# A change to a kernel

A Trainium2 kernel in Tile. Each change is traced through the code before it is run; then its result is given, and at the end why.

## The inputs

From the reference program:

~~~python
kernel_name = 'mk_conv_preact_d4_conv_nchw256_9e8b74'
~~~

The reference program's inputs, by name, type and shape:

~~~text
x: float32 [3, 256, 48, 48]
L0_conv_cv1_w: float32 [256, 256]
L0_conv_cv1_g: float32 [256]
L0_conv_cv1_b: float32 [256]
L0_conv_cv1_m: float32 [256]
L0_conv_cv1_v: float32 [256]
L0_conv_n1_g: float32 [2, 128]
L0_conv_n1_b: float32 [2, 128]
L0_conv_qkv_w: float32 [2, 384, 128]
L0_conv_qkv_b: float32 [2, 384]
L0_conv_proj_w: float32 [2, 128, 128]
L0_conv_proj_b: float32 [2, 128]
L0_conv_n2_g: float32 [2, 128]
L0_conv_n2_b: float32 [2, 128]
L0_conv_f1_w: float32 [2, 256, 128]
L0_conv_f1_b: float32 [2, 256]
L0_conv_f2_w: float32 [2, 128, 256]
L0_conv_f2_b: float32 [2, 128]
L0_conv_cv2_w: float32 [256, 512]
L0_conv_cv2_g: float32 [256]
L0_conv_cv2_b: float32 [256]
L0_conv_cv2_m: float32 [256]
L0_conv_cv2_v: float32 [256]
L1_conv_routing_ws: float32 [256, 8]
L1_conv_weight: float32 [8, 256, 256, 3, 3]
L2_conv_weight: float32 [256, 256, 3, 3]
L2_conv_bias: float32 [256]
L3_conv_norm_w: float32 [256]
L3_conv_norm_b: float32 [256]
L3_conv_in_proj_w: float32 [1024, 256]
L3_conv_conv_w: float32 [512, 1, 4]
L3_conv_conv_b: float32 [512]
L3_conv_x_proj_w: float32 [48, 512]
L3_conv_dt_proj_w: float32 [512, 16]
L3_conv_dt_proj_b: float32 [512]
L3_conv_A_log: float32 [512, 16]
L3_conv_D_param: float32 [512]
L3_conv_out_proj_w: float32 [256, 512]
~~~

## The kernel

This version passes the check below. Parts that the changes do not touch are left out, as marked.

~~~python
import numpy as np
from contextlib import ExitStack
import concourse.bass as bass
import concourse.tile as tile
from concourse import mybir
from concourse.masks import make_identity
from concourse._compat import with_exitstack
F32 = mybir.dt.float32
I32 = mybir.dt.int32
AF = mybir.ActivationFunctionType
ALU = mybir.AluOpType
AX = mybir.AxisListType
# ... lines 13 to 22 left out
CH = 384
# ... lines 24 to 84 left out
):
# ... lines 86 to 96 left out
        at = VEC_AT[name] + i
# ... lines 98 to 131 left out
    def norm_steps(views, mat, psum, tag, stats=None, known=None):
        n = len(views)
        mv = known
        if known is None:
            mv = small.tile([P, 2, 2], F32, name="mv")
        for i, view in enumerate(views if known is None else ()):
            if stats is None:
# ... lines 139 to 253 left out
        at = (0 if h == 0 else HR + 1) * PW
# ... lines 255 to 302 left out
    with ExitStack() as l0:
# ... lines 304 to 436 left out
        with ExitStack() as p2:
# ... lines 438 to 444 left out
            for i in range(NB):
# ... lines 446 to 502 left out
                def attention(kts):
# ... lines 504 to 535 left out
                    def sum_strip(old, src, z):
                        at = z * P % old.n
                        for h in range(HEADS):
                            nc.tensor.matmul(
                                old.den[h * HD : (h + 1) * HD, at : at + P], ones[:, :HD],
                                src[:, h, z * P : (z + 1) * P],
                                start=src is old.p and z == 0, stop=src is old.part and z == 3,
# ... lines 543 to 570 left out
                    def normalise(old):
# ... lines 572 to 613 left out
                    def plan_of(at):
# ... lines 615 to 619 left out
                        after_short = old is not None and old.groups < NT
                        last = at == len(jobs) - 1
                        if old:
# ... lines 623 to 628 left out
                            if not short:
                                put(15, normalise, old)
                        if after_short:
                            put(4, normalise, known[at - 2])
# ... lines 633 to 682 left out
                    for at, job in enumerate(jobs):
# ... lines 684 to 687 left out
                        for group in range(k.groups):
# ... lines 689 to 699 left out
                            if (g, c, group) in asides:
                                got = next(asides[g, c, group], None)
                                if got is not None:
# ... lines 703 to 729 left out
                    for z in waiting:
                        done = known[z]
                        normalise(done)
# ... lines 733 to 736 left out
                def attend_exact(g, kt):
                    for nt in range(NT):
                        q = queries(g, nt * P, P)
                        acc = psa.tile([P, 512], F32, name="acc")
                        for h in range(HEADS):
# ... lines 742 to 767 left out
                            for m0 in range(0, NT, 4):
                                k = min(4, NT - m0)
                                pt = one().rearrange("p (j n) -> p j n", j=4)
                                for j in range(k):
                                    nc.tensor.transpose(
                                        pt[:, j, :], pr[:, (m0 + j) * P : (m0 + j + 1) * P], ident
# ... lines 774 to 776 left out
                                for j in range(k):
                                    nc.tensor.matmul(
                                        acc[r, :P],
                                        vt[:, m0 + j, g * P + h * HD : g * P + (h + 1) * HD],
                                        ptb[:, j, :], start=m0 + j == 0, stop=m0 + j == NT - 1,
# ... lines 782 to 819 left out
                if i + 1 < NB:
                    next_wn, next_qkb = {}, {}
                    held = None
                    for b in ORDER:
                        for c in range(NCH):
                            f = hidden(b, c)
                            if held is not None:
# ... lines 827 to 863 left out
        def concatenated(b, c, yc, xc):
# ... lines 865 to 876 left out
            both = xs[b][:, :, c * CH : (c + 1) * CH]
            nc.gpsimd.tensor_tensor(both, both, xc, ALU.add)
# ... lines 879 to 896 left out
        for n, b in enumerate(ORDER):
            held = None
            for c in range(NCH):
                f = hidden(b, c)
                if held is not None:
# ... lines 902 to 938 left out
        at = 0
# ... lines 940 to 949 left out
    def w3_rooms():
        block = upools[0].tile([P, 6, 3, CT, 256], F32, name="u")
        block = block.rearrange("p a b c d -> p (a b c d)")
        w3v.update(divide(
            block, ("w3sb", P, (NW3,)), ("winx", P, (CT, DI * P)), ("taps", P, (DI, DCONV, P)), ("convc", P, (DI * DCONV,)),
            ("amat", P, (DI * DS,)), ("rep", P, (4, 32)), ("less", P, (2, P)), ("zero", P, (8,)),
            ("xn0", P, (CT, XH)), ("xn1", P, (CT, XH)), ("xi", P, (3, XH)),
            ("dtsb", DTR + 1, (DI * P,)),
        ))
        rooms["xn"] = [w3v["xn0"], w3v["xn1"]]
        pieces = [wst.tile([P, 3 * 256], F32, name="wconv") for _ in range(6)]
        halves = [t.rearrange("p (t n) -> p t n", t=2) for t in pieces]
        for name, got in zip(("xg", "sq", "ot"), (halves[:2], halves[2:3], halves[3:5])):
            rooms[name] = got
        rooms["dbc"] = [halves[5][:96, j, :] for j in range(2)]
    def w3_loads():
        nc.sync.dma_start(w3v["w3sb"], w3)
        nc.sync.dma_start(w3v["dtsb"], dtw)
        nc.sync.dma_start(w3v["winx"], w3x.rearrange("(t p) n -> p t n", p=P))
        nc.sync.dma_start(w3v["convc"], convw)
        nc.scalar.activation(w3v["amat"], v("A_log", 0, DI * DS), AF.Exp)
        nc.vector.tensor_scalar(w3v["amat"], w3v["amat"], -1.0, None, ALU.mult)
        for r in range(4):
            nc.vector.tensor_reduce(
                w3v["rep"][:, r, :], ident.rearrange("p (q d) -> p d q", d=32), AX.X, ALU.add
            )
        nc.vector.tensor_tensor(w3v["less"][:, 0, :], ident, mean2, ALU.subtract)
        nc.vector.tensor_scalar(w3v["less"][:, 1, :], mean2, -1.0, None, ALU.mult)
        nc.vector.memset(w3v["zero"], 0.0)
    def x2_rooms():
        block = xpools[2].tile([P, CT, N], F32, name="x2").rearrange("p a b -> p (a b)")
        for name, t in divide(
            block, ("u", P, (DI, CH)), ("dtu", P, (DI, CH)), ("dt", P, (DI, CH))
        ):
            rooms[name] = [t]
    def tap_matrices(m):
        for k in range(DCONV):
            at = m * DCONV + k
            nc.scalar.activation(
                w3v["taps"][:, m, k, :], ident, AF.Copy, scale=w3v["convc"][:, at : at + 1]
            )
    def x1_rooms():
        block = xpools[1].tile([P, CT, N], F32, name="x1").rearrange("p a b -> p (a b)")
        for name, t in divide(
            block, ("bc0", P, (4, CH)), ("bc1", P, (4, CH)), ("sz", P, (DI, CH))
        ):
            rooms[name] = [t]
    def w(name, at, n):
        a = W3_AT[name] + at
        return w3v["w3sb"][:, a : a + n]
    todo = [(b, c) for b in ORDER for c in range(NCH)]
    def fetch(at):
        k = chunks[at] = Chunk()
        k.at = at
        k.b, k.c = todo[at]
        k.before = chunks.get(at - 1)
        k.xg = room(k, "xg")
        nc.sync.dma_start(k.xg, xd[k.b][:, :, k.c * CH : (k.c + 1) * CH])
    class Chunk:
        pass
    whole = [psg.tile([P, 512], F32, name=f"ps_g{j}") for j in range(2)]
    bank = [t[:, :CH] for t in whole]
    def group_scale(k):
        sc, sh = norm3[k.b]
        for ct in range(CT):
            nc.scalar.activation(
                k.xg[:, ct, :], k.xg[:, ct, :], AF.Identity,
                bias=sh[:, ct : ct + 1], scale=sc[:, ct : ct + 1],
            )
    def less_mean(k):
        for to in range(CT):
            for ct in range(CT):
                nc.tensor.matmul(
                    bank[to], w3v["less"][:, int(to != ct), :], k.xg[:, ct, :],
                    start=ct == 0, stop=ct == CT - 1,
                )
    def square_mean(k):
        for ct in range(CT):
            nc.tensor.matmul(
                bank[1], mean2, k.sq[:, ct, :], start=ct == 0, stop=ct == CT - 1
            )
# ... lines 1031 to 1036 stand in the diff
        var = bank[1]
        nc.scalar.activation(var, var, AF.Ln, bias=epst)
        nc.scalar.activation(var, var, AF.Exp, scale=-0.5)
    def normalise(k):
        rs = bank[1].unsqueeze(1).broadcast_to([P, CT, CH])
        nc.vector.tensor_tensor(k.xg, k.xg, rs, ALU.mult)
    def tokens(k):
        xn = k.xn = room(k, "xn")
        if k.c == 0:
            nc.gpsimd.memset(xn[:, :, : DCONV - 1], 0.0)
        else:
            nc.scalar.copy(xn[:, :, : DCONV - 1], k.before.xn[:, :, CH:])
        for ct in range(CT):
            nc.scalar.activation(
                xn[:, ct, DCONV - 1 :], k.xg[:, ct, :], AF.Identity,
                bias=v("norm_b", ct), scale=v("norm_w", ct),
            )
    def project_x(k, m):
        for ct in range(CT):
            nc.tensor.matmul(
                whole[m % 2][:, :XH], w3v["winx"][:, ct, m * P : (m + 1) * P], k.xn[:, ct, :],
                start=ct == 0, stop=ct == CT - 1,
            )
    def take_x(k, m):
        nc.scalar.copy(w3v["xi"][:, m % 3, :], whole[m % 2][:, :XH])
    def taps(k, m):
        for tap in range(DCONV):
            nc.tensor.matmul(
                bank[m % 2], w3v["taps"][:, m, tap, :], w3v["xi"][:, m % 3, tap : tap + CH],
                start=tap == 0, stop=tap == DCONV - 1,
            )
    def take_u(k, m):
        if m == 0:
            k.u = room(k, "u")
        nc.scalar.activation(
            k.u[:, m, :], bank[m % 2], AF.Identity, bias=v("conv_b", m)
        )
    def silu(t):
        nc.scalar.activation(t, t, AF.Silu)
        exp_ln_tables()
    def project_u(k):
        for m in range(DI):
            nc.tensor.matmul(
                bank[0][:96], w("x", m * 96, 96), k.u[:, m, :],
                start=m == 0, stop=m == DI - 1,
            )
    def take_dbc(k):
        dbc = k.dbc = room(k, "dbc")
        nc.scalar.activation(
            dbc, bank[0][:96], AF.Identity, bias=ident[:96, DTR : DTR + 1]
        )
        bcd = dram.tile([2, DS, CH], F32, name="bcd")
        k.bc = []
        for j in range(2):
            nc.sync.dma_start(bcd[j], dbc[32 * (j + 1) : 32 * (j + 1) + DS, :])
            t = room(k, f"bc{j}")
            for i in range(4):
                src = bcd[j].rearrange("(g i) n -> i g n", i=4)[i : i + 1]
                nc.sync.dma_start(t[32 * i : 32 * i + 32], src.broadcast_to([32, 4, CH]))
            k.bc.append(t)
        k.dt = room(k, "dt")
        k.dtu = room(k, "dtu")
    def project_dt(k, m0):
        for j in range(2):
            m = m0 + j
            nc.tensor.matmul(
# ... lines 1103 to 1113 stand in the diff
            m, pdt = m0 + j, bank[j]
            nc.vector.scalar_tensor_tensor(pdt, pdt, 0.0, k.dt[:, m, :], ALU.max, ALU.add)
            nc.vector.tensor_tensor(k.dtu[:, m, :], pdt, k.u[:, m, :], ALU.mult)
    def keep_dt(k, m0):
        for j in range(2):
            nc.scalar.copy(k.dt[:, m0 + j, :], bank[j])
        if m0 == 0:
            k.dtd, k.dtud = {}, {}
        d = k.dtd[m0] = dram.tile([P, 2, CH], F32, name=f"dtd{m0}")
        nc.sync.dma_start(d, k.dt[:, m0 : m0 + 2, :])
        d = k.dtud[m0] = dram.tile([P // 2, 2, CH], F32, name=f"dtud{m0}")
        nc.sync.dma_start(d, k.dtu[P // 2 :, m0 : m0 + 2, :])
    def project_z(k, m, j):
        for ct in range(CT):
            nc.tensor.matmul(
                bank[j], w("in", ct * 512 + m * P, P), k.xn[:, ct, DCONV - 1 :],
                start=ct == 0, stop=ct == CT - 1,
            )
    def take_z(k, m, j):
        if m == 0:
            k.sz = room(k, "sz")
        nc.scalar.copy(k.sz[:, m, :], bank[j])
    def project_y(k, mo, lo=0, hi=DI):
        if lo == 0:
            nc.tensor.matmul(bank[mo], ident, k.ot[:, mo, :], start=True, stop=False)
        for m in range(lo, hi):
            nc.tensor.matmul(
                bank[mo], w("out", m * 256 + mo * P, P), k.sz[:, m, :],
                start=False, stop=m == DI - 1,
            )
    def residual(k):
        k.ot = room(k, "ot")
        nc.sync.dma_start(k.ot, xd[k.b][:, :, k.c * CH : (k.c + 1) * CH])
    def store(k, mo):
        nc.scalar.copy(k.ot[:, mo, :], bank[mo])
        nc.sync.dma_start(
            out[k.b, mo * P : (mo + 1) * P, k.c * CH : (k.c + 1) * CH], k.ot[:, mo, :]
# ... lines 1151 to 1163 stand in the diff
        (1, DONE, 1, lambda k: take_x(k, 1)),
        (1, DONE, 1, lambda k: taps(k, 0)),
        (1, LATE, 1, lambda k: taps(k, 1)),
        (2, DONE, 1, lambda k: take_u(k, 0)),
# ... lines 1168 to 1175 stand in the diff
        (5, MID, 1, lambda k: take_u(k, 3)),
        (7, LATE, 1, lambda k: silu(k.u)),
# ... lines 1178 to 1194 stand in the diff
        (7, PE_, -1, lambda k: project_y(k, 1)),
        (8, MID, -1, lambda k: store(k, 1)),
# ... lines 1197 to 1208 stand in the diff
            if (when, where) == (j, place) and 0 <= at + rel < len(todo):
                stage(chunks[at + rel])
    def early_preparation():
        while (2, 1) not in stored:
            yield
        fetch(0)
        x2_rooms()
        k = chunks[0]
        yield
        while 2 not in norm3:
            yield
        group_scale(k)
        yield
# ... lines 1222 to 1227 stand in the diff
        tap_matrices(1)
        yield
        inverse_root(k)
        yield
        normalise(k)
        tokens(k)
        fetch(1)
        yield
        for m0 in (0, 2):
            for m in (m0, m0 + 1):
                project_x(k, m)
            yield
            for m in (m0, m0 + 1):
                take_x(k, m)
            if m0 == 0:
                tap_matrices(2)
                tap_matrices(3)
            yield
            for m in (m0, m0 + 1):
                taps(k, m)
            yield
            take_u(k, m0)
            take_u(k, m0 + 1)
            if m0 == 0:
                yield
        nc.scalar.activation(k.u, k.u, AF.Silu)
        yield
# ... lines 1255 to 1260 stand in the diff
        k = chunks[0]
        while 1 not in norm3 or (1, 1) not in stored:
            yield
        x1_rooms()
        project_u(k)
        yield
        take_dbc(k)
        yield
# ... lines 1269 to 1275 stand in the diff
            keep_dt(k, m)
            yield
        for m in (0, 2):
            for j in range(2):
                project_z(k, m + j, j)
            yield
            for j in range(2):
                take_z(k, m + j, j)
            yield
    with ExitStack() as l1:
        upools[1] = l1.enter_context(tc.tile_pool(name="up1", bufs=1))
        tmp = l1.enter_context(tc.tile_pool(name="tmp", bufs=2))
        ps = l1.enter_context(tc.tile_pool(name="ps1", bufs=5, space=PSUM))
        pss = l1.enter_context(tc.tile_pool(name="ps1s", bufs=1, space=PSUM))
        def products(u, vt, m, i):
            pc = ps.tile([P, 512], F32, tag="c", name="ps_c")
            for ct in range(CT):
                for dy in range(3):
                    nc.tensor.matmul(
                        pc[:, :HN], u[:, i, dy, ct, m * P : (m + 1) * P],
                        vt[:, i, ct, dy * TW : dy * TW + HN],
                        start=ct == 0 and dy == 0, stop=ct == CT - 1 and dy == 2,
                    )
            between()
            return pc[:, :HN]
        def output(b, h, m, u, vt, bias):
            xj = xs[b][:, m, :].rearrange("p (j n) -> p j n", j=4)[:, :, h * HN : (h + 1) * HN]
            tt, stt = nc.vector.tensor_tensor, nc.vector.scalar_tensor_tensor
            sums = []
            for i, j in ((1, 3), (4, 5)):
                pa, pb = products(u, vt, m, i), products(u, vt, m, j)
                cb = tmp.tile([P, HN], F32, name="cb")
                nc.scalar.copy(cb, pb)
                add = tmp.tile([P, HN], F32, name=f"add{i}")
                tt(add, pa, cb, ALU.add)
                sub = tmp.tile([P, HN], F32, name=f"sub{i}")
                tt(sub, pa, cb, ALU.subtract)
                sums += [add, sub]
            p, q, r, s = sums
            for k, (minus, more, f) in enumerate(((p, r, 1.0), (q, s, 2.0), (p, r, 4.0), (q, s, 8.0))):
                if bias is None:
                    tt(xj[:, k], xj[:, k], minus, ALU.subtract)
                else:
                    stt(xj[:, k], xj[:, k], bias[:, m : m + 1], minus, ALU.add, ALU.subtract)
                stt(xj[:, k], more, f, xj[:, k], ALU.mult, ALU.add)
            for i, k, f in ((0, 0, 1.5), (2, 3, 6.0)):
                stt(xj[:, k], products(u, vt, m, i), f, xj[:, k], ALU.mult, ALU.add)
        units = [(layer, b) for layer in range(2) for b in ORDER]
        beside = {0: mixed(1, upools[1], True), 1: mixed(0, upools[0], True), 2: plain(upools[1])}
        halves = [(k, h) for k in range(len(units)) for h in range(2)]
        def moments(b):
            mv = small.tile([P, 2, 2], F32, name="mv")
            less = small.tile([P, CT], F32, name="lessm")
            waste = pad.tile([P, 4, CT * (HR + 2) * PW + 2], F32, name="xpad")
            waste = waste.rearrange("p j n -> p (j n)")[:, :N]
            for ct in range(CT):
                nc.scalar.activation(
                    waste, xs[b][:, ct, :], AF.Identity, scale=1.0 / N,
                    accum_out=mv[:, ct, 0:1],
                )
                nc.scalar.activation(
                    less[:, ct : ct + 1], mv[:, ct, 0:1], AF.Identity, scale=-1.0 / HW
                )
                nc.scalar.activation(
                    waste, xs[b][:, ct, :], AF.Square, bias=less[:, ct : ct + 1],
                    scale=1.0 / HW, accum_out=mv[:, ct, 1:2],
                )
            return mv
        def next_norm(layer, b):
            last = layer and b == ORDER[-1]
            known = None if last else moments(b)
            for _ in range(9):
                yield
            _, sc, sh = yield from group_norm_steps(b, pss, "s", known=known)
            if layer == 0:
                norms[b] = sixth(sc, sh)
            else:
                keep = const.tile([P, 2, CT], F32, name=f"norm3{b}")
                nc.vector.tensor_copy(keep[:, 0, :], sc)
                nc.vector.tensor_copy(keep[:, 1, :], sh)
# ... lines 1356 to 1386 left out
        for n, (k, h) in enumerate(halves):
# ... lines 1388 to 1394 left out
            for m in range(2):
# ... lines 1396 to 1398 left out
                if m == 0 and behind is not None:
# ... lines 1400 to 1415 left out
    with ExitStack() as l3:
# ... lines 1417 to 1549 left out
        for s, (at, m, h) in enumerate(steps):
            if m == 0 and h == 1 and at + 2 <= last:
                fetch(at + 2)
            for part in range(8):
# ... lines 1554 to 1563 left out
                if part % 4 == 0:
                    run(at, j, BEGIN)
                if part % 4 == 1:
                    run(at, j, MID)
                if part % 4 == 2:
                    run(at, j, DONE)
                if h == 1 and part == 7 and s >= 3:
                    gate(*steps[s - 3][:2])
                if part % 4 == 3:
                    run(at, j, LATE)
                if part == 3:
                    run(at, j, PE_)
# ... lines 1576 to 1579 left out
            run(at, 4 * m + 2 * h + 1, PE_)
# ... lines 1581 to 1596 left out
def keep_order(tc, listed, mark):
# ... lines 1598 to 1601 left out
    before = {}
    start = next(i for i in reversed(range(len(listed))) if listed[i] is mark)
# ... lines 1604 to 1617 left out
        before[e] = ins.name
# ... lines 1619 to 1686 left out
~~~

## The check

Each version is built for the chip and then run in the instruction-level simulator with its race detector on. The run must end, and the outputs must be finite and agree with the reference within bounds. A version can fail by a data race, a semaphore race, a deadlock, NaN or inf, wrong values, a read of memory that it has not written, or a refusal by the build. The simulator fills memory that was never written with NaN and refuses most reads of bytes that still belong to an earlier tile. Tile gives a tile its slot at its first write; tiles of one tag take their slots in the order in which the code first writes them, while other ready work may be reordered; a deadlock over slots is found when the kernel is built.

## Change 1, to the kernel above

~~~diff
--- before.py
+++ after.py
@@ -1031,6 +1031,7 @@
     def centre(k):
         for ct in range(CT):
             nc.scalar.copy(k.xg[:, ct, :], bank[ct])
+    def squares(k):
         k.sq = room(k, "sq")
         nc.scalar.activation(k.sq, k.xg, AF.Square)
     def inverse_root(k):
@@ -1103,11 +1104,14 @@
                 bank[j], w3v["dtsb"][:, m * P : (m + 1) * P], k.dbc[: DTR + 1, :],
                 start=True, stop=True,
             )
-    def softplus(k, m0):
-        both = k.dt[:, m0 : m0 + 2, :]
+    def take_abs(k, m0):
         for j in range(2):
             nc.scalar.activation(k.dt[:, m0 + j, :], bank[j], AF.Abs)
+    def exp_of(k, m0):
+        both = k.dt[:, m0 : m0 + 2, :]
         nc.scalar.activation(both, both, AF.Exp, scale=-1.0)
+    def log_of(k, m0):
+        both = k.dt[:, m0 : m0 + 2, :]
         nc.scalar.activation(both, both, AF.Ln, bias=1.0)
     def take_dt(k, m0):
         for j in range(2):
@@ -1151,13 +1155,6 @@
         )
     BEGIN, MID, DONE, LATE, PE_ = range(5)
     plan = [
-        (12, MID, 2, group_scale),
-        (12, PE_, 2, less_mean),
-        (13, LATE, 2, centre),
-        (13, PE_, 2, square_mean),
-        (14, MID, 2, inverse_root),
-        (15, MID, 2, normalise),
-        (15, LATE, 2, tokens),
         (0, PE_, 1, lambda k: project_x(k, 0)),
         (0, PE_, 1, lambda k: project_x(k, 1)),
         (1, MID, 1, lambda k: take_x(k, 0)),
@@ -1168,8 +1165,8 @@
         (2, DONE, 1, lambda k: project_x(k, 2)),
         (2, LATE, 1, lambda k: take_u(k, 1)),
         (2, LATE, 1, lambda k: project_x(k, 3)),
-        (3, LATE, 1, lambda k: take_x(k, 2)),
-        (3, LATE, 1, lambda k: taps(k, 2)),
+        (3, DONE, 1, lambda k: take_x(k, 2)),
+        (3, DONE, 1, lambda k: taps(k, 2)),
         (4, BEGIN, 1, lambda k: take_x(k, 3)),
         (4, BEGIN, 1, lambda k: taps(k, 3)),
         (4, DONE, 1, lambda k: take_u(k, 2)),
@@ -1178,17 +1175,27 @@
         (8, BEGIN, 1, project_u),
         (8, LATE, 1, take_dbc),
         (8, PE_, 1, lambda k: project_dt(k, 0)),
-        (9, LATE, 1, lambda k: softplus(k, 0)),
-        (10, DONE, 1, lambda k: take_dt(k, 0)),
-        (10, LATE, 1, lambda k: keep_dt(k, 0)),
-        (10, PE_, 1, lambda k: project_dt(k, 2)),
-        (11, LATE, 1, lambda k: softplus(k, 2)),
-        (12, MID, 1, lambda k: take_dt(k, 2)),
-        (12, DONE, 1, lambda k: keep_dt(k, 2)),
+        (9, MID, 1, lambda k: take_abs(k, 0)),
+        (9, DONE, 1, lambda k: exp_of(k, 0)),
+        (9, LATE, 1, lambda k: log_of(k, 0)),
+        (10, BEGIN, 1, lambda k: take_dt(k, 0)),
+        (10, MID, 1, lambda k: keep_dt(k, 0)),
+        (10, MID, 1, lambda k: project_dt(k, 2)),
+        (10, LATE, 1, lambda k: take_abs(k, 2)),
+        (11, BEGIN, 1, lambda k: exp_of(k, 2)),
+        (11, MID, 1, lambda k: log_of(k, 2)),
+        (11, LATE, 1, lambda k: take_dt(k, 2)),
+        (12, BEGIN, 1, lambda k: keep_dt(k, 2)),
+        (11, DONE, 2, group_scale),
+        (12, BEGIN, 2, less_mean),
+        (12, LATE, 2, centre),
+        (13, BEGIN, 2, squares),
+        (13, BEGIN, 2, square_mean),
+        (13, LATE, 2, inverse_root),
+        (14, MID, 2, normalise),
+        (14, LATE, 2, tokens),
     ]
     after = [
-        (0, MID, 0, lambda k: k.at and take_z(k, 2, 0)),
-        (0, MID, 0, lambda k: k.at and take_z(k, 3, 1)),
         (2, MID, -1, residual),
         (5, BEGIN, -1, lambda k: project_y(k, 0)),
         (6, MID, -1, lambda k: store(k, 0)),
@@ -1197,12 +1204,14 @@
     ]
     last_of_all = [(3, LATE, 0, lambda k: silu(k.sz))]
     gating = [
-        (13, PE_, 1, lambda k: project_z(k, 0, 0)),
-        (14, DONE, 1, lambda k: take_z(k, 0, 0)),
-        (14, PE_, 1, lambda k: project_z(k, 1, 0)),
-        (15, MID, 1, lambda k: take_z(k, 1, 0)),
-        (15, PE_, 1, lambda k: project_z(k, 2, 0)),
-        (15, PE_, 1, lambda k: project_z(k, 3, 1)),
+        (13, BEGIN, 1, lambda k: project_z(k, 0, 0)),
+        (13, PE_, 1, lambda k: project_z(k, 1, 0)),
+        (13, LATE, 1, lambda k: take_z(k, 0, 0)),
+        (14, DONE, 1, lambda k: take_z(k, 1, 0)),
+        (14, DONE, 1, lambda k: project_z(k, 2, 0)),
+        (14, PE_, 1, lambda k: project_z(k, 3, 1)),
+        (15, MID, 1, lambda k: take_z(k, 2, 0)),
+        (15, DONE, 1, lambda k: take_z(k, 3, 1)),
     ]
     def run(at, j, place):
         for when, where, rel, stage in after + plan + gating + last_of_all:
@@ -1222,6 +1231,7 @@
         less_mean(k)
         yield
         centre(k)
+        squares(k)
         tap_matrices(0)
         yield
         square_mean(k)
@@ -1255,6 +1265,8 @@
         k = chunks[1]
         for stage in (group_scale, less_mean, centre, square_mean, inverse_root, normalise):
             stage(k)
+            if stage is centre:
+                squares(k)
             yield
         tokens(k)
         yield
@@ -1269,7 +1281,9 @@
         for m in (0, 2):
             project_dt(k, m)
             yield
-            softplus(k, m)
+            take_abs(k, m)
+            exp_of(k, m)
+            log_of(k, m)
             yield
             take_dt(k, m)
             yield
~~~

### Trace

1. Hunks in order.
 - `centre` splits; `squares` takes the `sq` room and the Square.
 - `softplus` splits into `take_abs`, `exp_of` and `log_of`, over `k.dt` and banks 0 and 1.
 - `plan` moves the rel 2 stages from slots 12–15 to 11–14.
 - `take_x(2)` and `taps(2)` move from LATE to DONE of slot 3.
 - The dt stages are re-timed over slots 9–12.
 - `after` loses its two `take_z` entries at (0, MID, 0).
 - `gating` puts all four z projections and takes in slots 13–15.
 - Three `early_preparation` hunks call the new functions.

2. Order of places. In the step loop, `part % 4` runs BEGIN, MID, DONE, LATE. PE_ follows LATE, at part 3 or after the part loop. Inside one place, `run` walks `after + plan + gating + last_of_all` in list order. Tile derives dependencies from that traced order, so the main question is whether each `bank[0]` or `bank[1]` value is consumed before the next writer is traced.

3. Slots 0–5.
 - 0 PE_: `project_x` 0 and 1 fill both banks.
 - 1: `take_x(0)` at MID; `take_x(1)` then `taps(0)` to bank 0 at DONE; `taps(1)` to bank 1 at LATE.
 - 2: `take_u(0)` then `project_x(2)` at DONE; `take_u(1)` then `project_x(3)` at LATE.
 - 3 DONE: `take_x(2)` reads bank 0, then `taps(2)` writes it.
 - 4 BEGIN: `take_x(3)`, then `taps(3)` on bank 1. 4 DONE: `take_u(2)` empties bank 0.
 - 5 BEGIN: `project_y(0)` takes bank 0. 5 MID: `take_u(3)` empties bank 1.

 The earlier `taps(2)` reads `xi[:, 2]`, written by the `take_x(2)` listed directly before it. `take_x(3)` reuses `xi[:, 0]`, whose reader `taps(0)` was traced in slot 1. Both banks close here.

4. Slots 6–9. `store(0)` reads bank 0 at 6 MID, and `project_y(1)` uses bank 1 at 7 PE_. `project_u` takes bank 0 at 8 BEGIN, `store(1)` empties bank 1 at 8 MID, and `take_dbc` empties bank 0 at 8 LATE. `project_dt(0)` at 8 PE_ finds both free. At slot 9 come `take_abs(0)` MID, `exp_of(0)` DONE and `log_of(0)` LATE, the order of the old body. `both` is redefined in each of the two functions that use it.

5. Slots 10–12. Does `project_dt(2)`, now at 10 MID, overwrite dt 0 before it is kept? `take_dt(0)` writes the clipped sum into the banks at 10 BEGIN. At 10 MID the list holds `keep_dt(k, 0)` and then `project_dt(k, 2)`, so the copy to `k.dt[:, 0:2]` precedes the matmul. `take_abs(2)` at 10 LATE writes `k.dt[:, 2:4]`, disjoint from the DMA source of `dtd0`. Then `exp_of(2)` is at 11 BEGIN, `log_of(2)` at 11 MID and `take_dt(2)` at 11 LATE. At 12 BEGIN `keep_dt(k, 2)` stands above `less_mean`, which then writes both banks for chunk at+2. Had that list order been reversed, dt 2 would be lost; it is not.

6. Slots 12–15.
 - 12 LATE: `centre` empties both banks into `xg`.
 - 13 BEGIN: `squares`, then `square_mean` into bank 1; `project_z(0,0)` into bank 0.
 - 13 LATE: `inverse_root` works in bank 1; `take_z(0,0)` reads bank 0.
 - 13 PE_: `project_z(1,0)` into bank 0. Its list position above `take_z(0,0)` suggests a clobber, but LATE is called before PE_.
 - 14 MID: `normalise` reads bank 1 for the last time.
 - 14 DONE: `take_z(1,0)`, then `project_z(2,0)` on bank 0.
 - 14 PE_: `project_z(3,1)` on bank 1, already free.
 - 15: `take_z(2,0)` MID and `take_z(3,1)` DONE.

 The next 0 PE_ therefore finds both banks empty, without the removed entries.

7. Is `xn` still right under the moved `tokens`? `tokens` of chunk at+2 runs at 14 LATE, before `project_z(k, 3, 1)` of chunk at+1 at 14 PE_. `rooms["xn"]` holds two buffers, `xn0` and `xn1`; consecutive chunks take different ones if `room` alternates, and its body is left out. The halo copy only reads `k.before.xn`. The buffer that chunk at+2 reuses was chunk at's, whose last z projection was in the previous period.

8. `xg`, `sq` and `sz`. `fetch(at + 2)` is at the start of slot 2, well before `group_scale` at 11 DONE. `sq` has one room; its reader `square_mean` directly follows `squares`. `k.sz` is assigned in `take_z` with m == 0, now at 13 LATE, before the other three. `silu(k.sz)` at slot 3 LATE of the next period comes after all four takes. The printed `x1_rooms` gives `sz` one buffer, while `project_y(-1)` reads an older chunk; any extension lies in omitted lines. The reads of chunk at-1's `sz` end at 7 PE_, before 13 LATE. For chunk at itself the overlap of the two chunks' `sz` exists at the old 14 DONE as well, so a second room is needed with or without this shift.

9. Ends. Chunk 0 gets its z in `early_preparation`; the removed entries had `k.at and`, skipping chunk 0. `gating` with rel 1 starts at chunk 1, and the last chunk is served one period earlier, under `0 <= at + rel < len(todo)`. Chunk 1's normalisation is early too; `squares(k)` runs after `centre` and before `square_mean`. Chunk 0 gets `squares` likewise, and its three softplus parts run in the old order.

10. Hardware rules. No new operand kinds appear: ScalarE reads PSUM fp32, and `scalar_tensor_tensor` has one PSUM and one SBUF tensor input. Each group's first matmul on a bank has `start`, and no second group opens in that bank before the first stops. The Trainium skill's PSUM page warns that a second starting group clears the first's bits; this order keeps groups apart. Same-bank engine pairs are ordered by Tile.

11. DRAM tiles. `dtd0` and `dtd2` are written somewhat earlier. The move is a fraction of a slot for `dtd0` and `dtd2` alike.

12. Weighing. Every bank value is consumed before its overwrite, every moved producer precedes its reader, and both ends of the chunk sequence are covered. The riskiest new access is `less_mean` at 12 BEGIN over the dt banks, closed by `keep_dt(k, 2)` listed before it. The remaining risk is in omitted rooms. The forecast is a pass.

Verdict before the run: it passes the check (chance of passing: 85 in 100).

### Result

The version passed the check. It also gave the right result on a Trainium2 chip.

## Why change 1 passed

A near version produced NaN or inf:

~~~text
NonfiniteError: hs_15067 has 437 nonfinite elements, 42.67578125%
~~~

From that version to this one:

~~~diff
--- before.py
+++ after.py
@@ -1156,12 +1156,4 @@
     BEGIN, MID, DONE, LATE, PE_ = range(5)
     plan = [
-        (11, DONE, 2, group_scale),
-        (12, BEGIN, 2, less_mean),
-        (12, LATE, 2, centre),
-        (13, BEGIN, 2, squares),
-        (13, BEGIN, 2, square_mean),
-        (13, LATE, 2, inverse_root),
-        (14, MID, 2, normalise),
-        (14, LATE, 2, tokens),
         (0, PE_, 1, lambda k: project_x(k, 0)),
         (0, PE_, 1, lambda k: project_x(k, 1)),
@@ -1195,4 +1187,12 @@
         (11, LATE, 1, lambda k: take_dt(k, 2)),
         (12, BEGIN, 1, lambda k: keep_dt(k, 2)),
+        (11, DONE, 2, group_scale),
+        (12, BEGIN, 2, less_mean),
+        (12, LATE, 2, centre),
+        (13, BEGIN, 2, squares),
+        (13, BEGIN, 2, square_mean),
+        (13, LATE, 2, inverse_root),
+        (14, MID, 2, normalise),
+        (14, LATE, 2, tokens),
     ]
     after = [
~~~

The tight place is slot 12 BEGIN, where two stages share both PSUM banks. `take_dt(k, 2)` leaves the finished dt values for m = 2 and 3 in `bank[0]` and `bank[1]`, and `keep_dt` copies them out with `nc.scalar.copy(k.dt[:, m0 + j, :], bank[j])`. `less_mean` for the next chunk writes the same two banks. `run` goes through `after + plan + gating + last_of_all` in list order, so position in `plan` decides which is traced first, and Tile orders the accesses accordingly. Here `(12, BEGIN, 1, lambda k: keep_dt(k, 2))` stands above `(12, BEGIN, 2, less_mean)`.

The near version differs only in that the eight rel 2 entries stand at the head of `plan`. The one place they share with a moved-over bank user is 12 BEGIN. There `less_mean` is traced first, and `keep_dt` then copies centred activations as dt, correctly synchronised but the wrong data. Centred values can be negative, while `amat` is minus an exponential, so a later exponential of their product can exceed 1, and the scan that multiplies by it likely overflows. That matches `437 nonfinite elements` in `hs_15067`, though the message names no pair and the scan is not printed. The rule comes from the code: list order within one place.

The trace in hindsight. The forecast was right. Steps 5 and 12 decided it: they name `less_mean` at 12 BEGIN over the dt banks, closed by `keep_dt(k, 2)` listed above it, and step 5 even states that the reverse order would lose dt 2, which is the near version. Recounted: the bank hand-overs of slots 0 to 15, the two `xn` buffers and the half-slot moves of both `keep_dt` entries hold. Step 7 rested on the unseen body of `room`, step 8 on rooms for `sz` left out; the pass settles these for the checked run.

To carry over. When stages run from a list filtered by slot and place, check, for each place that holds two stages on one PSUM bank, that the reader of the old value stands above the writer of the new one in the list.
